# A change to a kernel

A Trainium2 kernel in raw Bass. Each change is traced through the code before it is run; then its result is given, and at the end why.

## The inputs

From the reference program:

~~~python
kernel_name = 'mk_rec_standalone_d1_rec_r8_9c95ec'
~~~

The reference program's inputs, by name, type and shape:

~~~text
r_keys: float32 [2048, 200, 64]
r_queries: float32 [2048, 1, 64]
r_mask: int32 [2048, 200]
L0_rec_W1: float32 [256, 80]
L0_rec_b1: float32 [80]
L0_rec_alpha1: float32 [80]
L0_rec_g1: float32 [80]
L0_rec_be1: float32 [80]
L0_rec_W2: float32 [80, 40]
L0_rec_b2: float32 [40]
L0_rec_alpha2: float32 [40]
L0_rec_g2: float32 [40]
L0_rec_be2: float32 [40]
L0_rec_W3: float32 [40, 1]
L0_rec_b3: float32 [1]
L0_rec_alpha3: float32 [1]
L0_rec_g3: float32 [1]
L0_rec_be3: float32 [1]
~~~

## The kernel

This version passes the check below.

~~~python
from contextlib import ExitStack
import concourse.bass as bass
from concourse import mybir
F32 = mybir.dt.float32
I32 = mybir.dt.int32
ALU = mybir.AluOpType
ACT = mybir.ActivationFunctionType
P = 128
BATCHES, TOKENS, E = 2048, 200, 64
H1, H2 = 80, 40
EPS = 1e-8
TINY = 2.0 ** -40
BANK = 512
GROUPS = BATCHES // 8
COLS = 4 * TOKENS
RING = 4
BLOCKS = GROUPS // RING
MAIN = 64
REST = H1 - MAIN
MCOLS = 2 * H1
TILES_C = GROUPS // 2
FULL = 16
FULLS = TILES_C // FULL
RING_C = 4
UNITS = BATCHES // 32
RING_D = 4
POOL_B = 400
POOL_C = 240
CUT_B = 2 * COLS - POOL_B
CUT_C = 2 * COLS - POOL_C
X3_HALF = FULLS * TOKENS
CHUNKS = (96, 104)
CH = max(CHUNKS)
K_ID = 0
K_GA = K_ID + P
K_GB = K_GA + P
K_SA = K_GB + P
K_SB = K_SA + H1
K_G2 = K_SB + H1
K_S2 = K_G2 + P
K_G3 = K_S2 + 2 * H2
K_COLS = K_G3 + P
(Q_B1A, Q_B1B, Q_G1, Q_BE1, Q_AL1, Q_B2, Q_G2, Q_BE2, Q_AL2, Q_W3A, Q_W3B, Q_B3, Q_G3, Q_BE3,
 Q_AL3, Q_W2) = range(16)
Q_COLS = Q_W2 + H2
def mask_dice_attention(nc, keysT, keysU, queriesT, mask, w1, params, consts, x1_main, x1_rest, x2_dram, out):
    with ExitStack() as ctx:
        def sb(name, shape, dt=F32):
            return ctx.enter_context(nc.sbuf_tensor(name, shape, dt))
        def sem(name):
            return ctx.enter_context(nc.semaphore(name))
        def sems(name, n):
            return [sem(f"{name}{r}") for r in range(n)]
        psum = ctx.enter_context(nc.psum_tensor("psum", [P, 8, BANK], F32))
        con = sb("con", [P, K_COLS])
        par = sb("par", [P, Q_COLS])
        w1s = sb("w1s", [P, 4, H1])
        wA = sb("wA", [P, H1])
        wArest = sb("wArest", [P, 2 * REST])
        wB = sb("wB", [P, MCOLS])
        wD = sb("wD", [P, MCOLS])
        tmp = sb("tmp", [P, 16])
        w2d = sb("w2d", [P, 64])
        w3z = sb("w3z", [P, 62])
        sc1 = sb("sc1", [P, 4])
        sc2 = sb("sc2", [P, 4])
        sc3 = sb("sc3", [P, 4])
        n_ad = max(RING * (COLS + 4 * MCOLS + COLS) + 2 * 2 * TOKENS + 2 * (GROUPS * 4) + GROUPS
                   + 6 * (2 * GROUPS + GROUPS // 2),
                   RING_D * 2 * 4 * BANK + 2 * (BATCHES + 32) + RING_D * 2 * 64 + 2 * RING_D * BANK)
        n_bc = max(RING * (2 * 2 * COLS + COLS) + 12 * GROUPS,
                   2 * RING_C * 2 * COLS + 3 * FULLS * 2 * TOKENS)
        arena_ad = sb("arena_ad", [P, n_ad])
        arena_bc = sb("arena_bc", [P, n_bc])
        def cutter(arena):
            at = [0]
            def cut(n):
                at[0] += n
                return arena[:, at[0] - n:at[0]]
            return cut
        cut = cutter(arena_ad)
        keysA = cut(RING * COLS).rearrange("p (r n) -> p r n", r=RING)
        wM = cut(RING * 4 * MCOLS).rearrange("p (r j m) -> p r j m", r=RING, j=4)
        xMain = cut(RING * COLS).rearrange("p (r n) -> p r n", r=RING)
        xRest = cut(2 * 2 * TOKENS).rearrange("p (r n) -> p r n", r=2)
        qT = cut(GROUPS * 4)
        cMain = cut(GROUPS * 4)
        cRest = cut(GROUPS)
        stMain = cut(6 * 2 * GROUPS)
        stRest = cut(6 * GROUPS // 2)
        cut = cutter(arena_ad)
        keysD = cut(RING_D * 2 * 4 * BANK).rearrange("p (r c t n) -> p r c t n", r=RING_D, c=2, t=4)
        sT = cut(2 * (BATCHES + 32)).rearrange("p (c n) -> p c n", c=2)
        sU = cut(RING_D * 2 * 64).rearrange("p (r c n) -> p r c n", r=RING_D, c=2)
        oD = cut(2 * RING_D * BANK).rearrange("p (s u n) -> p s u n", s=2, u=RING_D)
        cut = cutter(arena_bc)
        x1 = cut(RING * 2 * COLS).rearrange("p (r n) -> p r n", r=RING)
        h1 = cut(RING * 2 * COLS).rearrange("p (r n) -> p r n", r=RING)
        x2 = cut(RING * COLS).rearrange("p (r n) -> p r n", r=RING)
        st2 = cut(12 * GROUPS)
        cut = cutter(arena_bc)
        x2c = cut(RING_C * 2 * COLS).rearrange("p (r g n) -> p r g n", r=RING_C, g=2)
        x3 = cut(FULLS * 2 * TOKENS)
        s3 = cut(FULLS * 2 * TOKENS)
        maskF = cut(FULLS * 2 * TOKENS)
        maskI = s3.bitcast(I32)
        p2 = cut(RING_C * 2 * COLS).rearrange("p (r n) -> p r n", r=RING_C)
        st3 = sb("st3", [P, 6 * FULLS])
        const_loaded = sem("const_loaded")
        keysA_loaded = sems("keysA_loaded", RING)
        x1main_stored = sems("x1main_stored", RING)
        x1rest_stored = sems("x1rest_stored", 2)
        x1_loaded = sems("x1_loaded", RING)
        x2_stored = sems("x2_stored", RING)
        x2c_loaded = sems("x2c_loaded", RING_C)
        mask_loaded = sem("mask_loaded")
        keysD_loaded = sems("keysD_loaded", RING_D)
        out_stored = sems("out_stored", 2)
        small = sem("small")
        setup_done = sem("setup_done")
        c_ready = sem("c_ready")
        wM_built = sems("wM_built", RING)
        wM_scaled = sems("wM_scaled", RING)
        x1_done = sems("x1_done", RING)
        main_out = sems("main_out", 2)
        rest_out = sems("rest_out", 2)
        st_main_done = sems("st_main_done", RING)
        st_rest_done = sems("st_rest_done", 2)
        stat_in = sem("stat_in")
        stat_sum = sem("stat_sum")
        root_in = sem("root_in")
        root_out = sem("root_out")
        dice_ready = sem("dice_ready")
        p1_ready = sems("p1_ready", RING)
        h1_ready = sems("h1_ready", RING)
        y1_ready = sems("y1_ready", RING)
        pool_b = sem("pool_b")
        x2_done = sems("x2_done", RING)
        x2_out = sems("x2_out", RING)
        st2_done = sems("st2_done", RING)
        p2_ready = sems("p2_ready", RING_C)
        h2_ready = sems("h2_ready", RING_C)
        y2_ready = sems("y2_ready", RING_C)
        pool_c = sem("pool_c")
        mask_ready = sem("mask_ready")
        xm_ready = sem("xm_ready")
        x3_done = sems("x3_done", RING_C)
        x3_out = sem("x3_out")
        p3_ready = sem("p3_ready")
        s_ready = sem("s_ready")
        sT_done = sem("sT_done")
        sT_out = sems("sT_out", 2)
        sU_ready = sems("sU_ready", RING_D)
        o_done = sems("o_done", RING_D)
        o_out = sems("o_out", RING_D)
        def wait_reuse(eng, s, n):
            if not (isinstance(n, int) and n == 0):
                eng.wait_ge(s, n)
        block = ctx.enter_context(nc.Block())
        @block.sync
        def _(sp):
            sp.dma_start(con[:, :], consts).then_inc(const_loaded, 16)
            sp.dma_start(par[:, :], params).then_inc(const_loaded, 16)
            w1_v = w1.rearrange("(i e) c -> e i c", i=4)
            for h in range(2):
                sp.dma_start(w1s[64 * h:64 * h + 64, :, :], w1_v).then_inc(const_loaded, 16)
            sp.dma_start(qT, queriesT).then_inc(const_loaded, 16)
            def load_keys(i, r):
                sp.dma_start(keysA[:, r, :], keysT[bass.ds(RING * i + r, 1), :, :]
                             .rearrange("a p n -> (a p) n")).then_inc(keysA_loaded[r], 16)
            def store_x1(i, r):
                sp.wait_ge(main_out[r % 2], 2 * i + (r // 2 + 1))
                sp.dma_start(x1_main[bass.ds(RING * i + r, 1), :, :].rearrange("a p n -> (a p) n"),
                             xMain[:, r, :]).then_inc(x1main_stored[r], 16)
                if r % 2:
                    b = r // 2
                    sp.wait_ge(rest_out[b], i + 1)
                    sp.dma_start(x1_rest[bass.ds(2 * i + b, 1), :, :].rearrange("a p n -> (a p) n"),
                                 xRest[:, b, :]).then_inc(x1rest_stored[b], 16)
            for r in range(RING):
                load_keys(0, r)
            with sp.Fori(1, BLOCKS) as i:
                for r in range(RING):
                    sp.wait_ge(x1_done[r], i)
                    load_keys(i, r)
                    store_x1(i - 1, r)
            for r in range(RING):
                store_x1(BLOCKS - 1, r)
            for r in range(RING):
                sp.wait_ge(x1main_stored[r], 16 * BLOCKS)
            for b in range(2):
                sp.wait_ge(x1rest_stored[b], 16 * BLOCKS)
            def load_x1(i, r):
                sp.dma_start(x1[0:MAIN, r, :].rearrange("c (h n) -> c h n", h=2),
                             x1_main[bass.ds(RING * i + r, 1), :, :]
                             .rearrange("a (h c) n -> (a c) h n", h=2)).then_inc(x1_loaded[r], 16)
                g = r % 2
                rest = x1_rest[bass.ds(2 * i + r // 2, 1), :, g * TOKENS:(g + 1) * TOKENS]
                for h in range(2):
                    sp.dma_start(x1[MAIN:H1, r, h * COLS:(h + 1) * COLS].rearrange("c (j t) -> c j t", j=4),
                                 rest.rearrange("a (j h c) t -> h (a c) j t", j=4, h=2)[h]
                                 ).then_inc(x1_loaded[r], 16)
            def store_x2(i, r):
                sp.wait_ge(x2_out[r], i + 1)
                for h in range(2):
                    sp.dma_start(x2_dram[bass.ds(RING * i + r, 1), h * H2:(h + 1) * H2, :]
                                 .rearrange("a c n -> (a c) n"),
                                 x2[64 * h:64 * h + H2, r, :]).then_inc(x2_stored[r], 16)
            for r in range(RING):
                load_x1(0, r)
            with sp.Fori(1, BLOCKS) as i:
                for r in range(RING):
                    sp.wait_ge(x2_done[r], i)
                    load_x1(i, r)
                    store_x2(i - 1, r)
            for r in range(RING):
                store_x2(BLOCKS - 1, r)
            for r in range(RING):
                sp.wait_ge(x2_stored[r], 32 * BLOCKS)
                sp.wait_ge(st2_done[r], BLOCKS)
            sp.dma_start(maskI, mask).then_inc(mask_loaded, 16)
            def load_x2(F, t):
                sp.dma_start(x2c[0:2 * H2, t % RING_C, :, :],
                             x2_dram[bass.ds(2 * (FULL * F + t), 2), :, :].rearrange("g c n -> c g n")
                             ).then_inc(x2c_loaded[t % RING_C], 16)
            def load_unit(i, r):
                for c, n in enumerate(CHUNKS):
                    sp.dma_start(keysD[0:n, r, c, :, :],
                                 keysU[bass.ds(RING_D * i + r, 1), c * CHUNKS[0]:c * CHUNKS[0] + n, :, :]
                                 .rearrange("a p t n -> (a p) t n")).then_inc(keysD_loaded[r], 16)
            for t in range(RING_C):
                load_x2(0, t)
            for r in range(RING_D):
                load_unit(0, r)
            for t in range(RING_C, FULL):
                sp.wait_ge(x3_done[t % RING_C], t // RING_C)
                load_x2(0, t)
            with sp.Fori(1, FULLS) as F:
                for t in range(FULL):
                    sp.wait_ge(x3_done[t % RING_C], (FULL // RING_C) * F + t // RING_C)
                    load_x2(F, t)
            def store_out(i, s):
                for b in range(8):
                    sp.dma_start(out[bass.ds(RING_D * i, RING_D), :, b, :].rearrange("u t e -> t u e"),
                                 oD[b:b + 97:32, s, :, E * b:E * b + E]).then_inc(out_stored[s], 16)
            def blocks_d(i, s):
                for r in range(RING_D):
                    sp.wait_ge(o_done[r], i)
                    load_unit(i, r)
                for r in range(RING_D):
                    sp.wait_ge(o_out[r], i)
                store_out(i - 1, s)
            n_d = UNITS // RING_D
            with sp.Fori(0, n_d // 2 - 1) as i2:
                blocks_d(2 * i2 + 1, 0)
                blocks_d(2 * i2 + 2, 1)
            blocks_d(n_d - 1, 0)
            for r in range(RING_D):
                sp.wait_ge(o_out[r], n_d)
            store_out(n_d - 1, 1)
            for s in range(2):
                sp.wait_ge(out_stored[s], 16 * 8 * (n_d // 2))
        @block.gpsimd
        def _(pool):
            pool.wait_ge(setup_done, 1)
            def add_wB(i, r):
                pool.wait_ge(wM_scaled[r], i + 1)
                pool.tensor_tensor(wM[:, r, :, :], wM[:, r, :, :],
                                   wB[:, :].unsqueeze(1).broadcast_to([P, 4, MCOLS]),
                                   ALU.add).then_inc(wM_built[r], 1)
            with pool.Fori(0, BLOCKS) as i:
                for r in range(RING):
                    add_wB(i, r)
            beta1 = sc1[0:H1, 2:3].broadcast_to([H1, POOL_B])
            def gate1_pool(i, r):
                pool.wait_ge(p1_ready[r], i + 1)
                y = h1[0:H1, r, CUT_B:]
                pool.tensor_tensor(y, y, beta1, ALU.add).then_inc(pool_b, 1)
                pool.wait_ge(pool_b, RING * i + (r + 1))
                pool.tensor_tensor(y, y, x1[0:H1, r, CUT_B:], ALU.mult).then_inc(y1_ready[r], 1)
            with pool.Fori(0, BLOCKS) as i:
                for r in range(RING):
                    gate1_pool(i, r)
            beta2 = sc2[0:2 * H2, 2:3].broadcast_to([2 * H2, POOL_C])
            pool.wait_ge(mask_loaded, 16)
            pool.tensor_scalar(maskF, maskI, -1.0, 1.0, ALU.mult, ALU.add).then_inc(mask_ready, 1)
            with pool.Fori(0, FULLS) as F:
                for t in range(FULL):
                    q = t % RING_C
                    pool.wait_ge(p2_ready[q], (FULL // RING_C) * F + (t // RING_C + 1))
                    y = p2[0:2 * H2, q, CUT_C:]
                    pool.tensor_tensor(y, y, beta2, ALU.add).then_inc(pool_c, 1)
                    pool.wait_ge(pool_c, FULL * F + (t + 1))
                    pool.tensor_tensor(y, y, x2c[0:2 * H2, q, 1, CUT_C - COLS:], ALU.mult
                                       ).then_inc(y2_ready[q], 1)
            pool.wait_ge(x3_out, FULLS)
            pool.wait_ge(mask_ready, 1)
            for n in range(2):
                pool.tensor_tensor(maskF[:, n * X3_HALF:(n + 1) * X3_HALF], maskF[:, n * X3_HALF:(n + 1) * X3_HALF],
                                   x3[:, n * X3_HALF:(n + 1) * X3_HALF], ALU.mult).then_inc(xm_ready, 1)
        @block.tensor
        def _(pe):
            pe.wait_ge(setup_done, 1)
            half = GROUPS * 2
            for n in range(2):
                for h in range(2):
                    rows = slice(64 * h, 64 * h + 64)
                    pe.matmul(psum[rows, n, 0:half], wA[rows, 0:MAIN], qT[rows, n * half:(n + 1) * half],
                              start=True, stop=True)
            qj = qT.rearrange("p (g j) -> p j g", j=4)
            for j in range(4):
                last = pe.matmul(psum[32 * j:32 * j + 32, 2, 0:GROUPS], wArest[:, :], qj[:, j, :],
                                 start=True, stop=True)
            last.then_inc(c_ready, 1)
            pe.wait_ge(small, SMALL_C)
            def x1_group(i, r):
                s, b = r % 2, r // 2
                pe.wait_ge(keysA_loaded[r], 16 * i + 16)
                wait_reuse(pe, main_out[s], 2 * i + r // 2)
                if s == 0:
                    wait_reuse(pe, rest_out[b], i)
                pe.wait_ge(wM_built[r], i + 1)
                for j in range(4):
                    c = (j % 2) * TOKENS
                    pe.matmul(psum[:, 2 * s + j // 2, c:c + TOKENS], wM[:, r, j, 0:2 * MAIN],
                              keysA[:, r, j * TOKENS:(j + 1) * TOKENS], start=True, stop=True)
                for j in range(4):
                    last = pe.matmul(psum[32 * j:32 * j + 32, 4 + b, s * TOKENS:(s + 1) * TOKENS],
                                     wM[:, r, j, 2 * MAIN:MCOLS], keysA[:, r, j * TOKENS:(j + 1) * TOKENS],
                                     start=True, stop=True)
                last.then_inc(x1_done[r], 1)
            for r in range(RING):
                x1_group(0, r)
            with pe.Fori(1, BLOCKS) as i:
                for r in range(RING):
                    x1_group(i, r)
            def averages(step, outs):
                pe.wait_ge(stat_in, step)
                for col, terms in outs:
                    for n, (k, m, v) in enumerate(terms):
                        last = pe.matmul(psum[0:m, 6, col:col + 1], con[:, k:k + m], tmp[:, v:v + 1],
                                         start=(n == 0), stop=(n == len(terms) - 1))
                last.then_inc(stat_sum, 1)
            averages(1, [(0, [(K_GA, P, 0)]), (3, [(K_GB, P, 2)])])
            averages(2, [(1, [(K_SA, H1, 0), (K_SB, H1, 2)]), (2, [(K_SA, H1, 4), (K_SB, H1, 6)])])
            pe.wait_ge(dice_ready, 1)
            def x2_group(i, r):
                wait_reuse(pe, x2_out[r], i)
                pe.wait_ge(h1_ready[r], i + 1)
                for a in range(2):
                    for h in range(2):
                        c = h * COLS + a * (COLS // 2)
                        if c + COLS // 2 > CUT_B and a == 1:
                            pe.wait_ge(y1_ready[r], i + 1)
                        last = pe.matmul(psum[64 * h:64 * h + 64, 2 * r + a, 0:COLS // 2], w2d[0:H1, :],
                                         h1[0:H1, r, c:c + COLS // 2], start=True, stop=True)
                last.then_inc(x2_done[r], 1)
            for r in range(RING):
                x2_group(0, r)
            with pe.Fori(1, BLOCKS) as i:
                for r in range(RING):
                    x2_group(i, r)
            averages(3, [(0, [(K_G2, P, 0)])])
            averages(4, [(1, [(K_S2, 2 * H2, 0)]), (2, [(K_S2, 2 * H2, 4)])])
            pe.wait_ge(dice_ready, 2)
            def x3_full(F):
                wait_reuse(pe, x3_out, F)
                for t in range(FULL):
                    q = t % RING_C
                    pe.wait_ge(h2_ready[q], (FULL // RING_C) * F + (t // RING_C + 1))
                    for g in range(2):
                        for a in range(2):
                            ct = 2 * g + a
                            c = g * COLS + a * 2 * TOKENS
                            if ct == 3:
                                pe.wait_ge(y2_ready[q], (FULL // RING_C) * F + (t // RING_C + 1))
                            last = pe.matmul(psum[32 * ct:32 * ct + 32, 0, 0:2 * TOKENS],
                                             w3z[0:2 * H2, 30 - 2 * t:62 - 2 * t],
                                             p2[0:2 * H2, q, c:c + 2 * TOKENS],
                                             start=(t == 0), stop=(t == FULL - 1))
                    last.then_inc(x3_done[q], 1)
            x3_full(0)
            with pe.Fori(1, FULLS) as F:
                x3_full(F)
            averages(5, [(0, [(K_G3, P, 0)])])
            averages(6, [(1, [(K_G3, P, 4)])])
            for n in range(FULLS):
                pe.wait_ge(s_ready, n + 1)
                if n >= 2:
                    pe.wait_ge(sT_out[0], n)
                    pe.wait_ge(sT_out[1], n - 1)
                for par_ in range(2):
                    c0 = (2 * n + par_) * TOKENS
                    for c, m in enumerate(CHUNKS):
                        last = pe.transpose(psum[0:m, c + 2 * (n % 2), par_ * P:(par_ + 1) * P],
                                            s3[:, c0:c0 + m], con[:, K_ID:K_ID + P])
                        c0 += m
                last.then_inc(sT_done, 1)
            def unit_sums(i, r):
                pe.wait_ge(keysD_loaded[r], 32 * i + 32)
                wait_reuse(pe, o_out[r], i)
                pe.wait_ge(sU_ready[r], i + 1)
                for c, n in enumerate(CHUNKS):
                    for t in range(4):
                        last = pe.matmul(psum[32 * t:32 * t + 32, 4 + r, :], sU[0:n, r, c, 8 * t:8 * t + 32],
                                         keysD[0:n, r, c, t, :], start=(c == 0), stop=(c == 1))
                last.then_inc(o_done[r], 1)
            for r in range(RING_D):
                unit_sums(0, r)
            with pe.Fori(1, UNITS // RING_D) as i:
                for r in range(RING_D):
                    unit_sums(i, r)
        @block.scalar
        def _(act):
            def root(n):
                act.wait_ge(root_in, n)
                act.activation(tmp[:, 9:10], tmp[:, 8:9], ACT.Sqrt).then_inc(root_out, 1)
            def scale_wD(i, r):
                wait_reuse(act, x1_done[r], i)
                act.wait_ge(setup_done, 1)
                for j in range(4):
                    last = act.activation(wM[:, r, j, :], wD[:, :], ACT.Identity, bias=0.0,
                                          scale=qT[:, bass.ds(4 * RING * i + 4 * r + j, 1)])
                last.then_inc(wM_scaled[r], 1)
            for r in range(RING):
                scale_wD(0, r)
            with act.Fori(1, BLOCKS) as i:
                for r in range(RING):
                    scale_wD(i, r)
            root(1)
            act.wait_ge(dice_ready, 1)
            def sigmoid1(i, r):
                act.wait_ge(x1_loaded[r], 48 * i + 48)
                wait_reuse(act, x2_done[r], i)
                act.activation(h1[0:H1, r, :], x1[0:H1, r, :], ACT.Sigmoid, bias=sc1[0:H1, 1:2],
                               scale=sc1[0:H1, 0:1]).then_inc(p1_ready[r], 1)
            def x2_from_psum(i, r):
                act.wait_ge(x2_done[r], i + 1)
                wait_reuse(act, x2_stored[r], 32 * i)
                wait_reuse(act, st2_done[r], i)
                act.activation(x2[:, r, :].rearrange("p (a n) -> p a n", a=2),
                               psum[:, 2 * r:2 * r + 2, 0:COLS // 2], ACT.Identity,
                               bias=par[:, Q_B2:Q_B2 + 1]).then_inc(x2_out[r], 1)
            for r in range(RING):
                sigmoid1(0, r)
                if r >= 2:
                    x2_from_psum(0, r - 2)
            with act.Fori(1, BLOCKS) as i:
                for r in range(RING):
                    sigmoid1(i, r)
                    x2_from_psum(i if r >= 2 else i - 1, (r - 2) % RING)
            for r in (2, 3):
                x2_from_psum(BLOCKS - 1, r)
            root(2)
            act.wait_ge(dice_ready, 2)
            def sigmoid2(F):
                for t in range(FULL):
                    q = t % RING_C
                    act.wait_ge(x2c_loaded[q], 16 * ((FULL // RING_C) * F + (t // RING_C + 1)))
                    wait_reuse(act, x3_done[q], (FULL // RING_C) * F + t // RING_C)
                    act.activation(p2[0:2 * H2, q, :], x2c[0:2 * H2, q, :, :].rearrange("p g n -> p (g n)"),
                                   ACT.Sigmoid, bias=sc2[0:2 * H2, 1:2], scale=sc2[0:2 * H2, 0:1]
                                   ).then_inc(p2_ready[q], 1)
            sigmoid2(0)
            with act.Fori(1, FULLS) as F:
                sigmoid2(F)
            root(3)
            act.wait_ge(dice_ready, 3)
            act.wait_ge(mask_ready, 1)
            for n in range(4):
                part = slice(n * X3_HALF // 2, (n + 1) * X3_HALF // 2)
                act.activation(s3[:, part], x3[:, part], ACT.Sigmoid, bias=sc3[:, 1:2], scale=sc3[:, 0:1]
                               ).then_inc(p3_ready, 1)
            m = CHUNKS[1]
            for n in range(FULLS):
                act.wait_ge(sT_done, n + 1)
                act.copy(sT[0:m, 1, 2 * P * n:2 * P * (n + 1)], psum[0:m, 1 + 2 * (n % 2), 0:2 * P]
                         ).then_inc(sT_out[1], 1)
            act.wait_ge(sT_out[0], FULLS + 1)
            act.wait_ge(sT_out[1], FULLS)
            def unit_scores(i, r):
                wait_reuse(act, o_done[r], i)
                act.wait_ge(dice_ready, 3)
                for c, n in enumerate(CHUNKS):
                    last = act.copy(sU[0:n, r, c, 0:56], sT[0:n, c, bass.ds(32 * (RING_D * i + r), 56)])
                last.then_inc(sU_ready[r], 1)
            for r in range(RING_D):
                unit_scores(0, r)
            with act.Fori(1, UNITS // RING_D) as i:
                for r in range(RING_D):
                    unit_scores(i, r)
        @block.vector
        def _(v):
            steps = [0]
            def link(ins):
                steps[0] += 1
                ins.then_inc(small, 1)
                v.wait_ge(small, steps[0])
            def col(k, rows=P):
                return tmp[0:rows, k:k + 1]
            v.wait_ge(const_loaded, 80)
            for t in (wB, wD, wArest, w2d, w3z, tmp):
                link(v.memset(t[:, :], 0.0))
            link(v.tensor_tensor(wA[:, :], w1s[:, 0, :], w1s[:, 2, :], ALU.add))
            for h in range(2):
                rows, main, at = slice(64 * h, 64 * h + 64), MAIN * h, REST * h
                link(v.tensor_copy(wArest[rows, at:at + REST], wA[rows, MAIN:H1]))
                for a, b, n in ((main, 0, MAIN), (2 * MAIN + at, MAIN, REST)):
                    link(v.tensor_tensor(wB[rows, a:a + n], w1s[rows, 1, b:b + n], w1s[rows, 2, b:b + n],
                                         ALU.subtract))
                    link(v.tensor_copy(wD[rows, a:a + n], w1s[rows, 3, b:b + n]))
            v.memset(tmp[:, 15:16], 0.0).then_inc(setup_done, 1)
            v.wait_ge(c_ready, 1)
            link(v.tensor_scalar(cMain.rearrange("p (a n) -> p a n", a=2), psum[:, 0:2, 0:2 * GROUPS],
                                 par[:, Q_B1A:Q_B1A + 1], None, ALU.add))
            link(v.tensor_scalar(cRest, psum[:, 2, 0:GROUPS], par[:, Q_B1B:Q_B1B + 1], None, ALU.add))
            assert steps[0] == SMALL_C
            def stats_main(i, r):
                v.wait_ge(main_out[r % 2], 2 * i + (r // 2 + 1))
                for a in range(2):
                    last = v.bn_stats(stMain[:, bass.ds(12 * (RING * i + r) + 6 * a, 6)],
                                      xMain[:, r, a * 2 * TOKENS:(a + 1) * 2 * TOKENS])
                last.then_inc(st_main_done[r], 1)
            def block_a(i):
                for r in range(RING):
                    s, b = r % 2, r // 2
                    wait_reuse(v, x1main_stored[r], 16 * i)
                    wait_reuse(v, st_main_done[r], i)
                    v.wait_ge(x1_done[r], i + 1)
                    c = cMain[:, bass.ds(4 * (RING * i + r), 4)].rearrange("p (a j) -> p a j", a=2)
                    v.tensor_tensor(xMain[:, r, :].rearrange("p (a j t) -> p a j t", a=2, j=2),
                                    psum[:, 2 * s:2 * s + 2, 0:2 * TOKENS].rearrange("p a (j t) -> p a j t", j=2),
                                    c.unsqueeze(3).broadcast_to([P, 2, 2, TOKENS]),
                                    ALU.add).then_inc(main_out[s], 1)
                    if s == 1:
                        wait_reuse(v, x1rest_stored[b], 16 * i)
                        wait_reuse(v, st_rest_done[b], i)
                        c = cRest[:, bass.ds(RING * i + 2 * b, 2)]
                        v.tensor_tensor(xRest[:, b, :].rearrange("p (g t) -> p g t", g=2),
                                        psum[:, 4 + b, 0:2 * TOKENS].rearrange("p (g t) -> p g t", g=2),
                                        c.unsqueeze(2).broadcast_to([P, 2, TOKENS]),
                                        ALU.add).then_inc(rest_out[b], 1)
                    if r:
                        stats_main(i, r - 1)
                stats_main(i, RING - 1)
                for b in range(2):
                    v.wait_ge(rest_out[b], i + 1)
                    v.bn_stats(stRest[:, bass.ds(12 * i + 6 * b, 6)], xRest[:, b, :]
                               ).then_inc(st_rest_done[b], 1)
            block_a(0)
            with v.Fori(1, BLOCKS) as i:
                block_a(i)
            def finish(layer, gamma, beta, sc):
                link(v.tensor_scalar(col(8), col(8), EPS, None, ALU.add))
                v.memset(tmp[:, 15:16], 0.0).then_inc(root_in, 1)
                v.wait_ge(root_out, layer)
                link(v.reciprocal(col(11), col(9)))
                link(v.tensor_tensor(col(12), col(11), col(11), ALU.mult))
                link(v.tensor_tensor(col(12), col(12), col(8), ALU.mult))
                link(v.tensor_scalar(col(12), col(12), -0.5, 1.5, ALU.mult, ALU.add))
                link(v.tensor_tensor(col(11), col(11), col(12), ALU.mult))
                link(v.tensor_tensor(sc[:, 0:1], col(11), par[:, gamma:gamma + 1], ALU.mult))
                link(v.tensor_tensor(col(12), col(10), sc[:, 0:1], ALU.mult))
                link(v.tensor_tensor(sc[:, 1:2], par[:, beta:beta + 1], col(12), ALU.subtract))
            def guarded(alpha, sc):
                link(v.tensor_scalar(col(12), par[:, alpha:alpha + 1], -1.0, 1.0, ALU.mult, ALU.add))
                link(v.tensor_scalar(col(13), col(12), 0.0, TINY, ALU.is_equal, ALU.mult))
                link(v.tensor_tensor(col(12), col(12), col(13), ALU.add))
                link(v.reciprocal(col(13), col(12)))
                link(v.tensor_tensor(sc[:, 2:3], col(13), par[:, alpha:alpha + 1], ALU.mult))
            def signal(s):
                v.memset(tmp[:, 15:16], 0.0).then_inc(s, 1)
            def spread(src_mean, src_var, avg, dst):
                link(v.tensor_tensor(col(7), col(src_mean), psum[:, 6, avg:avg + 1], ALU.subtract))
                link(v.tensor_tensor(col(7), col(7), col(7), ALU.mult))
                link(v.tensor_tensor(col(dst), col(7), col(src_var), ALU.add))
            for r in range(RING):
                v.wait_ge(st_main_done[r], BLOCKS)
            for b in range(2):
                v.wait_ge(st_rest_done[b], BLOCKS)
            link(v.bn_aggr(tmp[:, 0:2], stMain))
            link(v.bn_aggr(tmp[:, 2:4], stRest))
            signal(stat_in)
            v.wait_ge(stat_sum, 1)
            spread(0, 1, 0, 4)
            spread(2, 3, 3, 6)
            signal(stat_in)
            v.wait_ge(stat_sum, 2)
            link(v.tensor_copy(col(10, H1), psum[0:H1, 6, 1:2]))
            link(v.tensor_copy(col(8, H1), psum[0:H1, 6, 2:3]))
            finish(1, Q_G1, Q_BE1, sc1)
            guarded(Q_AL1, sc1)
            link(v.tensor_scalar(w2d[0:H1, 0:H2], par[0:H1, Q_W2:Q_W2 + H2], tmp[0:H1, 12:13], None, ALU.mult))
            signal(dice_ready)
            c0 = CUT_B
            def gate1(i, r):
                v.wait_ge(p1_ready[r], i + 1)
                v.scalar_tensor_tensor(out=h1[0:H1, r, 0:c0], in0=h1[0:H1, r, 0:c0], scalar=sc1[0:H1, 2:3],
                                       in1=x1[0:H1, r, 0:c0], op0=ALU.add, op1=ALU.mult
                                       ).then_inc(h1_ready[r], 1)
            def stats_x2(i, r):
                v.wait_ge(x2_out[r], i + 1)
                for a in range(2):
                    last = v.bn_stats(st2[:, bass.ds(12 * (RING * i + r) + 6 * a, 6)],
                                      x2[:, r, a * 2 * TOKENS:(a + 1) * 2 * TOKENS])
                last.then_inc(st2_done[r], 1)
            for r in range(RING):
                gate1(0, r)
                if r >= 3:
                    stats_x2(0, r - 3)
            with v.Fori(1, BLOCKS) as i:
                for r in range(RING):
                    gate1(i, r)
                    stats_x2(i if r >= 3 else i - 1, (r - 3) % RING)
            for r in (1, 2, 3):
                stats_x2(BLOCKS - 1, r)
            for r in range(RING):
                v.wait_ge(st2_done[r], BLOCKS)
            link(v.bn_aggr(tmp[:, 0:2], st2))
            signal(stat_in)
            v.wait_ge(stat_sum, 3)
            spread(0, 1, 0, 4)
            signal(stat_in)
            v.wait_ge(stat_sum, 4)
            link(v.tensor_copy(col(10, 2 * H2), psum[0:2 * H2, 6, 1:2]))
            link(v.tensor_copy(col(8, 2 * H2), psum[0:2 * H2, 6, 2:3]))
            finish(2, Q_G2, Q_BE2, sc2)
            guarded(Q_AL2, sc2)
            link(v.tensor_scalar(w3z[0:2 * H2, 30:32], par[0:2 * H2, Q_W3A:Q_W3A + 2], tmp[0:2 * H2, 12:13],
                                 None, ALU.mult))
            signal(dice_ready)
            with v.Fori(0, FULLS) as F:
                for t in range(FULL):
                    q = t % RING_C
                    v.wait_ge(p2_ready[q], (FULL // RING_C) * F + (t // RING_C + 1))
                    v.scalar_tensor_tensor(out=p2[0:2 * H2, q, 0:CUT_C], in0=p2[0:2 * H2, q, 0:CUT_C],
                                           scalar=sc2[0:2 * H2, 2:3],
                                           in1=x2c[0:2 * H2, q, :, :].rearrange("p g n -> p (g n)")[:, 0:CUT_C],
                                           op0=ALU.add, op1=ALU.mult).then_inc(h2_ready[q], 1)
                v.wait_ge(x3_done[(FULL - 1) % RING_C], (FULL // RING_C) * F + FULL // RING_C)
                v.tensor_scalar(x3[:, bass.ds(2 * TOKENS * F, 2 * TOKENS)], psum[:, 0, 0:2 * TOKENS],
                                par[:, Q_B3:Q_B3 + 1], None, ALU.add).then_inc(x3_out, 1)
            v.wait_ge(x3_out, FULLS)
            for F in range(FULLS):
                link(v.bn_stats(st3[:, 6 * F:6 * F + 6], x3[:, 2 * TOKENS * F:2 * TOKENS * (F + 1)]))
            link(v.bn_aggr(tmp[:, 0:2], st3[:, :]))
            signal(stat_in)
            v.wait_ge(stat_sum, 5)
            link(v.tensor_copy(col(10), psum[:, 6, 0:1]))
            spread(0, 1, 0, 4)
            signal(stat_in)
            v.wait_ge(stat_sum, 6)
            link(v.tensor_copy(col(8), psum[:, 6, 1:2]))
            finish(3, Q_G3, Q_BE3, sc3)
            guarded(Q_AL3, sc3)
            signal(dice_ready)
            quarter = X3_HALF // 2
            for n in range(4):
                part = slice(n * quarter, (n + 1) * quarter)
                v.wait_ge(p3_ready, n + 1)
                v.wait_ge(xm_ready, n // 2 + 1)
                v.scalar_tensor_tensor(out=s3[:, part], in0=s3[:, part], scalar=sc3[:, 2:3], in1=maskF[:, part],
                                       op0=ALU.add, op1=ALU.mult).then_inc(s_ready, 2)
            m = CHUNKS[0]
            v.memset(sT[:, :, BATCHES:BATCHES + 32], 0.0).then_inc(sT_out[0], 1)
            for n in range(FULLS):
                v.wait_ge(sT_done, n + 1)
                v.tensor_copy(sT[0:m, 0, 2 * P * n:2 * P * (n + 1)], psum[0:m, 2 * (n % 2), 0:2 * P]
                              ).then_inc(sT_out[0], 1)
            def sums_out(i2, s):
                for r in range(RING_D):
                    if r == 0:
                        wait_reuse(v, out_stored[s], 16 * 8 * i2)
                    v.wait_ge(o_done[r], 2 * i2 + (s + 1))
                    v.tensor_scalar(oD[:, s, r, :], psum[:, 4 + r, :], tmp[:, 12:13], None, ALU.mult
                                    ).then_inc(o_out[r], 1)
            for s in range(2):
                sums_out(0, s)
            with v.Fori(1, UNITS // RING_D // 2) as i2:
                for s in range(2):
                    sums_out(i2, s)
SMALL_C = 19
def kernel(**inputs):
    import numpy as np
    import concourse.bacc as bacc
    from concourse.bass_utils import run_bass_kernel_spmd as run
    f32 = np.float32
    a = {k: np.asarray(v) for k, v in inputs.items()}
    w = {k[len("L0_rec_"):]: v for k, v in a.items() if k.startswith("L0_rec_")}
    keys, queries, mask = a["r_keys"], a["r_queries"], a["r_mask"]
    keysT = np.ascontiguousarray(keys.reshape(GROUPS, 2, 4, TOKENS, E).transpose(0, 1, 4, 2, 3)
                                 ).reshape(GROUPS, P, COLS)
    queriesT = np.ascontiguousarray(queries.reshape(GROUPS, 2, 4, E).transpose(1, 3, 0, 2)).reshape(P, 4 * GROUPS)
    order = (8, 16, 2, 2, 2, 2)
    keysU = np.ascontiguousarray(
        keys.reshape(*order, TOKENS, E).transpose(0, 5, 2, 4, 1, 3, 6, 7)
        .reshape(UNITS, 4, 8, TOKENS, E).transpose(0, 3, 1, 2, 4)).reshape(UNITS, TOKENS, 4, BANK)
    maskU = np.ascontiguousarray(mask.reshape(*order, TOKENS).transpose(2, 4, 1, 3, 0, 5, 6)
                                 ).reshape(P, FULLS * 2 * TOKENS)
    par = np.zeros((P, Q_COLS), f32)
    par[:, Q_B1A] = np.tile(w["b1"][:MAIN], 2)
    par[:, Q_B1B] = np.tile(w["b1"][MAIN:], 8)
    for at, name in ((Q_G1, "g1"), (Q_BE1, "be1"), (Q_AL1, "alpha1")):
        par[:H1, at] = w[name]
    for h in range(2):
        par[64 * h:64 * h + H2, Q_B2] = w["b2"]
        par[H2 * h:H2 * h + H2, Q_W3A + h] = w["W3"][:, 0]
    for at, name in ((Q_G2, "g2"), (Q_BE2, "be2"), (Q_AL2, "alpha2")):
        par[:2 * H2, at] = np.tile(w[name], 2)
    for at, name in ((Q_B3, "b3"), (Q_G3, "g3"), (Q_BE3, "be3"), (Q_AL3, "alpha3")):
        par[:, at] = np.tile(w[name], P)
    par[:H1, Q_W2:] = w["W2"]
    con = np.zeros((P, K_COLS), f32)
    p = np.arange(P)
    chA, chB = p % MAIN, MAIN + p % REST
    ch2 = np.where(p % 64 < H2, p % 64, -1 - p)
    con[:, K_ID:K_ID + P] = np.eye(P)
    con[:, K_GA:K_GA + P] = (chA[:, None] == chA) / 2
    con[:, K_GB:K_GB + P] = (chB[:, None] == chB) / 8
    con[:, K_SA:K_SA + H1] = (chA[:, None] == np.arange(H1)) / 2
    con[:, K_SB:K_SB + H1] = (chB[:, None] == np.arange(H1)) / 8
    con[:, K_G2:K_G2 + P] = (ch2[:, None] == ch2) / 2
    con[:, K_S2:K_S2 + 2 * H2] = (ch2[:, None] == np.arange(2 * H2) % H2) / 2
    con[:, K_G3:K_G3 + P] = 1 / P
    nc = bacc.Bacc("TRN2", target_bir_lowering=False, num_devices=1)
    arrays, args = {}, []
    for name, x in (("keysT", keysT), ("keysU", keysU), ("queriesT", queriesT), ("mask", maskU),
                    ("w1", w["W1"]), ("params", par), ("consts", con)):
        arrays[name] = np.ascontiguousarray(x)
        args.append(nc.dram_tensor(name, x.shape, mybir.dt.from_np(x.dtype), kind="ExternalInput").ap())
    args.append(nc.dram_tensor("x1_main", (GROUPS, P, COLS), F32, kind="Internal").ap())
    args.append(nc.dram_tensor("x1_rest", (GROUPS // 2, P, 2 * TOKENS), F32, kind="Internal").ap())
    args.append(nc.dram_tensor("x2_dram", (GROUPS, 2 * H2, COLS), F32, kind="Internal").ap())
    args.append(nc.dram_tensor("out", (UNITS, 4, 8, E), F32, kind="ExternalOutput").ap())
    mask_dice_attention(nc, *args)
    got = run(nc, [arrays], core_ids=[0]).results[0]["out"]
    return np.ascontiguousarray(got.reshape(8, 2, 2, 2, 16, 2, E).transpose(0, 4, 2, 5, 3, 1, 6)
                                ).reshape(BATCHES, 1, E)
~~~

## The check

Each version is built for the chip and then run in the instruction-level simulator with its race detector on. The run must end, and the outputs must be finite and agree with the reference within bounds. A version can fail by a data race, a semaphore race, a deadlock, NaN or inf, wrong values, a read of memory that it has not written, or a refusal by the build. The simulator fills memory that was never written with NaN and refuses most reads of bytes that still belong to an earlier tile.

## Change 1, to the kernel above

~~~diff
--- before.py
+++ after.py
@@ -15,6 +15,8 @@
 COLS = 4 * TOKENS
 RING = 4
 BLOCKS = GROUPS // RING
+RING_X = 8
+BLOCKS_X = GROUPS // RING_X
 MAIN = 64
 REST = H1 - MAIN
 MCOLS = 2 * H1
@@ -68,7 +70,7 @@
         n_ad = max(RING * (COLS + 4 * MCOLS + COLS) + 2 * 2 * TOKENS + 2 * (GROUPS * 4) + GROUPS
                    + 6 * (2 * GROUPS + GROUPS // 2),
                    RING_D * 2 * 4 * BANK + 2 * (BATCHES + 32) + RING_D * 2 * 64 + 2 * RING_D * BANK)
-        n_bc = max(RING * (2 * 2 * COLS + COLS) + 12 * GROUPS,
+        n_bc = max(RING * (2 * COLS + COLS) + 12 * GROUPS,
                    2 * RING_C * 2 * COLS + 3 * FULLS * 2 * TOKENS)
         arena_ad = sb("arena_ad", [P, n_ad])
         arena_bc = sb("arena_bc", [P, n_bc])
@@ -93,8 +95,8 @@
         sT = cut(2 * (BATCHES + 32)).rearrange("p (c n) -> p c n", c=2)
         sU = cut(RING_D * 2 * 64).rearrange("p (r c n) -> p r c n", r=RING_D, c=2)
         oD = cut(2 * RING_D * BANK).rearrange("p (s u n) -> p s u n", s=2, u=RING_D)
+        x1 = cutter(arena_ad)(RING_X * 2 * COLS).rearrange("p (r n) -> p r n", r=RING_X)
         cut = cutter(arena_bc)
-        x1 = cut(RING * 2 * COLS).rearrange("p (r n) -> p r n", r=RING)
         h1 = cut(RING * 2 * COLS).rearrange("p (r n) -> p r n", r=RING)
         x2 = cut(RING * COLS).rearrange("p (r n) -> p r n", r=RING)
         st2 = cut(12 * GROUPS)
@@ -110,7 +112,7 @@
         keysA_loaded = sems("keysA_loaded", RING)
         x1main_stored = sems("x1main_stored", RING)
         x1rest_stored = sems("x1rest_stored", 2)
-        x1_loaded = sems("x1_loaded", RING)
+        x1_loaded = sems("x1_loaded", RING_X)
         x2_stored = sems("x2_stored", RING)
         x2c_loaded = sems("x2c_loaded", RING_C)
         mask_loaded = sem("mask_loaded")
@@ -132,8 +134,8 @@
         root_out = sem("root_out")
         dice_ready = sem("dice_ready")
         p1_ready = sems("p1_ready", RING)
-        h1_ready = sems("h1_ready", RING)
-        y1_ready = sems("y1_ready", RING)
+        h1_ready = sems("h1_ready", RING_X)
+        y1_ready = sems("y1_ready", RING_X)
         pool_b = sem("pool_b")
         x2_done = sems("x2_done", RING)
         x2_out = sems("x2_out", RING)
@@ -190,31 +192,42 @@
                 sp.wait_ge(x1main_stored[r], 16 * BLOCKS)
             for b in range(2):
                 sp.wait_ge(x1rest_stored[b], 16 * BLOCKS)
+            for r in range(RING):
+                sp.wait_ge(st_main_done[r], BLOCKS)
             def load_x1(i, r):
                 sp.dma_start(x1[0:MAIN, r, :].rearrange("c (h n) -> c h n", h=2),
-                             x1_main[bass.ds(RING * i + r, 1), :, :]
+                             x1_main[bass.ds(RING_X * i + r, 1), :, :]
                              .rearrange("a (h c) n -> (a c) h n", h=2)).then_inc(x1_loaded[r], 16)
                 g = r % 2
-                rest = x1_rest[bass.ds(2 * i + r // 2, 1), :, g * TOKENS:(g + 1) * TOKENS]
+                rest = x1_rest[bass.ds(RING_X // 2 * i + r // 2, 1), :, g * TOKENS:(g + 1) * TOKENS]
                 for h in range(2):
                     sp.dma_start(x1[MAIN:H1, r, h * COLS:(h + 1) * COLS].rearrange("c (j t) -> c j t", j=4),
                                  rest.rearrange("a (j h c) t -> h (a c) j t", j=4, h=2)[h]
                                  ).then_inc(x1_loaded[r], 16)
             def store_x2(i, r):
-                sp.wait_ge(x2_out[r], i + 1)
+                sp.wait_ge(x2_out[r % RING], 2 * i + (r // RING + 1))
                 for h in range(2):
-                    sp.dma_start(x2_dram[bass.ds(RING * i + r, 1), h * H2:(h + 1) * H2, :]
+                    sp.dma_start(x2_dram[bass.ds(RING_X * i + r, 1), h * H2:(h + 1) * H2, :]
                                  .rearrange("a c n -> (a c) n"),
-                                 x2[64 * h:64 * h + H2, r, :]).then_inc(x2_stored[r], 16)
-            for r in range(RING):
+                                 x2[64 * h:64 * h + H2, r % RING, :]).then_inc(x2_stored[r % RING], 16)
+            def blocks_b(i, first):
+                for r in range(RING_X):
+                    sp.wait_ge(h1_ready[r], i)
+                    sp.wait_ge(y1_ready[r], i)
+                    load_x1(i, r)
+                    if r >= 2:
+                        store_x2(i - 1, r - 2)
+                    elif not first:
+                        store_x2(i - 2, r + RING_X - 2)
+            for r in range(RING_X):
                 load_x1(0, r)
-            with sp.Fori(1, BLOCKS) as i:
-                for r in range(RING):
-                    sp.wait_ge(x2_done[r], i)
-                    load_x1(i, r)
-                    store_x2(i - 1, r)
-            for r in range(RING):
-                store_x2(BLOCKS - 1, r)
+            blocks_b(1, True)
+            with sp.Fori(2, BLOCKS_X) as i:
+                blocks_b(i, False)
+            for r in (RING_X - 2, RING_X - 1):
+                store_x2(BLOCKS_X - 2, r)
+            for r in range(RING_X):
+                store_x2(BLOCKS_X - 1, r)
             for r in range(RING):
                 sp.wait_ge(x2_stored[r], 32 * BLOCKS)
                 sp.wait_ge(st2_done[r], BLOCKS)
@@ -273,13 +286,13 @@
                     add_wB(i, r)
             beta1 = sc1[0:H1, 2:3].broadcast_to([H1, POOL_B])
             def gate1_pool(i, r):
-                pool.wait_ge(p1_ready[r], i + 1)
-                y = h1[0:H1, r, CUT_B:]
+                pool.wait_ge(p1_ready[r % RING], 2 * i + (r // RING + 1))
+                y = h1[0:H1, r % RING, CUT_B:]
                 pool.tensor_tensor(y, y, beta1, ALU.add).then_inc(pool_b, 1)
-                pool.wait_ge(pool_b, RING * i + (r + 1))
+                pool.wait_ge(pool_b, RING_X * i + (r + 1))
                 pool.tensor_tensor(y, y, x1[0:H1, r, CUT_B:], ALU.mult).then_inc(y1_ready[r], 1)
-            with pool.Fori(0, BLOCKS) as i:
-                for r in range(RING):
+            with pool.Fori(0, BLOCKS_X) as i:
+                for r in range(RING_X):
                     gate1_pool(i, r)
             beta2 = sc2[0:2 * H2, 2:3].broadcast_to([2 * H2, POOL_C])
             pool.wait_ge(mask_loaded, 16)
@@ -341,27 +354,33 @@
                         last = pe.matmul(psum[0:m, 6, col:col + 1], con[:, k:k + m], tmp[:, v:v + 1],
                                          start=(n == 0), stop=(n == len(terms) - 1))
                 last.then_inc(stat_sum, 1)
+            def warm_up():
+                for _ in range(4):
+                    pe.matmul(psum[:, 7, :], con[:, 0:P], con[:, 0:BANK], start=True, stop=True)
             averages(1, [(0, [(K_GA, P, 0)]), (3, [(K_GB, P, 2)])])
             averages(2, [(1, [(K_SA, H1, 0), (K_SB, H1, 2)]), (2, [(K_SA, H1, 4), (K_SB, H1, 6)])])
+            warm_up()
             pe.wait_ge(dice_ready, 1)
             def x2_group(i, r):
-                wait_reuse(pe, x2_out[r], i)
+                q = r % RING
+                wait_reuse(pe, x2_out[q], 2 * i + r // RING)
                 pe.wait_ge(h1_ready[r], i + 1)
                 for a in range(2):
                     for h in range(2):
                         c = h * COLS + a * (COLS // 2)
-                        if c + COLS // 2 > CUT_B and a == 1:
+                        if c + COLS // 2 > CUT_B:
                             pe.wait_ge(y1_ready[r], i + 1)
-                        last = pe.matmul(psum[64 * h:64 * h + 64, 2 * r + a, 0:COLS // 2], w2d[0:H1, :],
-                                         h1[0:H1, r, c:c + COLS // 2], start=True, stop=True)
-                last.then_inc(x2_done[r], 1)
-            for r in range(RING):
+                        last = pe.matmul(psum[64 * h:64 * h + 64, 2 * q + a, 0:COLS // 2], w2d[0:H1, :],
+                                         h1[0:H1, q, c:c + COLS // 2], start=True, stop=True)
+                last.then_inc(x2_done[q], 1)
+            for r in range(RING_X):
                 x2_group(0, r)
-            with pe.Fori(1, BLOCKS) as i:
-                for r in range(RING):
+            with pe.Fori(1, BLOCKS_X) as i:
+                for r in range(RING_X):
                     x2_group(i, r)
             averages(3, [(0, [(K_G2, P, 0)])])
             averages(4, [(1, [(K_S2, 2 * H2, 0)]), (2, [(K_S2, 2 * H2, 4)])])
+            warm_up()
             pe.wait_ge(dice_ready, 2)
             def x3_full(F):
                 wait_reuse(pe, x3_out, F)
@@ -430,27 +449,29 @@
             root(1)
             act.wait_ge(dice_ready, 1)
             def sigmoid1(i, r):
+                q = r % RING
                 act.wait_ge(x1_loaded[r], 48 * i + 48)
-                wait_reuse(act, x2_done[r], i)
-                act.activation(h1[0:H1, r, :], x1[0:H1, r, :], ACT.Sigmoid, bias=sc1[0:H1, 1:2],
-                               scale=sc1[0:H1, 0:1]).then_inc(p1_ready[r], 1)
+                wait_reuse(act, x2_done[q], 2 * i + r // RING)
+                act.activation(h1[0:H1, q, :], x1[0:H1, r, :], ACT.Sigmoid, bias=sc1[0:H1, 1:2],
+                               scale=sc1[0:H1, 0:1]).then_inc(p1_ready[q], 1)
             def x2_from_psum(i, r):
-                act.wait_ge(x2_done[r], i + 1)
-                wait_reuse(act, x2_stored[r], 32 * i)
-                wait_reuse(act, st2_done[r], i)
-                act.activation(x2[:, r, :].rearrange("p (a n) -> p a n", a=2),
-                               psum[:, 2 * r:2 * r + 2, 0:COLS // 2], ACT.Identity,
-                               bias=par[:, Q_B2:Q_B2 + 1]).then_inc(x2_out[r], 1)
-            for r in range(RING):
+                q, use = r % RING, 2 * i + r // RING
+                act.wait_ge(x2_done[q], use + 1)
+                wait_reuse(act, x2_stored[q], 32 * use)
+                wait_reuse(act, st2_done[q], use)
+                act.activation(x2[:, q, :].rearrange("p (a n) -> p a n", a=2),
+                               psum[:, 2 * q:2 * q + 2, 0:COLS // 2], ACT.Identity,
+                               bias=par[:, Q_B2:Q_B2 + 1]).then_inc(x2_out[q], 1)
+            for r in range(RING_X):
                 sigmoid1(0, r)
                 if r >= 2:
                     x2_from_psum(0, r - 2)
-            with act.Fori(1, BLOCKS) as i:
-                for r in range(RING):
+            with act.Fori(1, BLOCKS_X) as i:
+                for r in range(RING_X):
                     sigmoid1(i, r)
-                    x2_from_psum(i if r >= 2 else i - 1, (r - 2) % RING)
-            for r in (2, 3):
-                x2_from_psum(BLOCKS - 1, r)
+                    x2_from_psum(i if r >= 2 else i - 1, (r - 2) % RING_X)
+            for r in (RING_X - 2, RING_X - 1):
+                x2_from_psum(BLOCKS_X - 1, r)
             root(2)
             act.wait_ge(dice_ready, 2)
             def sigmoid2(F):
@@ -594,26 +615,28 @@
             signal(dice_ready)
             c0 = CUT_B
             def gate1(i, r):
-                v.wait_ge(p1_ready[r], i + 1)
-                v.scalar_tensor_tensor(out=h1[0:H1, r, 0:c0], in0=h1[0:H1, r, 0:c0], scalar=sc1[0:H1, 2:3],
+                q = r % RING
+                v.wait_ge(p1_ready[q], 2 * i + (r // RING + 1))
+                v.scalar_tensor_tensor(out=h1[0:H1, q, 0:c0], in0=h1[0:H1, q, 0:c0], scalar=sc1[0:H1, 2:3],
                                        in1=x1[0:H1, r, 0:c0], op0=ALU.add, op1=ALU.mult
                                        ).then_inc(h1_ready[r], 1)
             def stats_x2(i, r):
-                v.wait_ge(x2_out[r], i + 1)
+                q = r % RING
+                v.wait_ge(x2_out[q], 2 * i + (r // RING + 1))
                 for a in range(2):
-                    last = v.bn_stats(st2[:, bass.ds(12 * (RING * i + r) + 6 * a, 6)],
-                                      x2[:, r, a * 2 * TOKENS:(a + 1) * 2 * TOKENS])
-                last.then_inc(st2_done[r], 1)
-            for r in range(RING):
+                    last = v.bn_stats(st2[:, bass.ds(12 * (RING_X * i + r) + 6 * a, 6)],
+                                      x2[:, q, a * 2 * TOKENS:(a + 1) * 2 * TOKENS])
+                last.then_inc(st2_done[q], 1)
+            for r in range(RING_X):
                 gate1(0, r)
                 if r >= 3:
                     stats_x2(0, r - 3)
-            with v.Fori(1, BLOCKS) as i:
-                for r in range(RING):
+            with v.Fori(1, BLOCKS_X) as i:
+                for r in range(RING_X):
                     gate1(i, r)
-                    stats_x2(i if r >= 3 else i - 1, (r - 3) % RING)
-            for r in (1, 2, 3):
-                stats_x2(BLOCKS - 1, r)
+                    stats_x2(i if r >= 3 else i - 1, (r - 3) % RING_X)
+            for r in (RING_X - 3, RING_X - 2, RING_X - 1):
+                stats_x2(BLOCKS_X - 1, r)
             for r in range(RING):
                 v.wait_ge(st2_done[r], BLOCKS)
             link(v.bn_aggr(tmp[:, 0:2], st2))
~~~

### Trace

1. The diff, in order.
- `RING_X = 8` and `BLOCKS_X = 32` are added.
- The x1 term of `n_bc` shrinks.
- `x1` moves from `arena_bc` to a fresh cut at the start of `arena_ad`, with 8 slots. `h1`, `x2` and `st2` slide to the front of `arena_bc`.
- `x1_loaded`, `h1_ready` and `y1_ready` get 8 semaphores.
- SP gains waits on `st_main_done`. `load_x1`, `store_x2` and the block loop are rewritten.
- GpSimd `gate1_pool` is re-indexed.
- PE gets `warm_up` into bank 7, and `x2_group` is re-indexed.
- ScalarE `sigmoid1` and `x2_from_psum` are re-indexed.
- VectorE `gate1` and `stats_x2` are re-indexed.

2. Sizes. GROUPS = 256, COLS = 800, BLOCKS = 64, FULLS = 8. `n_ad` stays at max(15904, 25152) = 25152. `n_bc` is max(9600 + 3072, 12800 + 9600) = 22400. The new `x1` needs 8·1600 = 12800 columns, so it fits. Nothing runs out of bounds.

3. Phase A columns in `arena_ad`: keysA 0–3200, wM 3200–5760, xMain 5760–8960, xRest 8960–9760, qT 9760–10784, cMain 10784–11808, cRest 11808–12064, stMain 12064–15136, stRest 15136–15904. The new x1 spans 0–12800 on partitions 0–79. It therefore lies over all of keysA through cRest and over the first 736 columns of stMain.

4. Are keysA, wM, qT and cMain finished with when the loads begin? SP has waited for `x1main_stored[r]` at 16·64. Those stores follow `main_out`, which follows `x1_done`, so the matmuls and the builds of wM are over. The `main_out` producer also read cMain, and `rest_out` covers cRest through `x1rest_stored`. xMain's other reader is `stats_main`, which the new `sp.wait_ge(st_main_done[r], BLOCKS)` covers. These regions close.

5. Is xRest finished with? Its readers are the stores and `v.bn_stats(stRest[...], xRest[:, b, :])`, which increments `st_rest_done[b]`. In `block_a` that bn_stats is issued after `stats_main(i, RING - 1)`, so the last `st_main_done[3]` increment comes before it. SP waits on `st_main_done` and `x1rest_stored`, never on `st_rest_done`. Slot 5 of x1 is columns 8000–9600 and slot 6 is 9600–11200; both overlap xRest. On the last trip (i = 63), `load_x1(0, 5)` can write xRest while bn_stats reads it. Nothing orders the two.

6. Is stMain finished with? Its last reader is `link(v.bn_aggr(tmp[:, 0:2], stMain))`, issued after VectorE has waited for `st_main_done` and `st_rest_done`. SP can pass the same `st_main_done` value of 64 without waiting for bn_aggr. `load_x1(0, 7)` writes columns 11200–12800; its second half covers 12000–12800, hence stMain 12064–12800 on partitions 0–79. The first dependence of SP on anything after bn_aggr is `h1_ready[0]` in `blocks_b(1, True)`, but all eight initial `load_x1(0, r)` are issued before it. The read and the DMA write are unordered. If the DMA landed first, the averages would take in x1 values.

7. The sliding of `arena_bc`: h1 is 0–6400, x2 6400–9600, st2 9600–12672. The later layout has x2c 0–6400, x3 6400–9600, s3 9600–12800. `sp.dma_start(maskI, mask)` writes s3 after waits on `x2_stored` and `st2_done`. VectorE's `v.bn_aggr(tmp[:, 0:2], st2)` comes after those same `st2_done` values, and SP does not wait for it. In the earlier layout st2 sat at 16000–19072, under p2, which ScalarE writes only after `dice_ready` 2. The new placement makes another unordered pair.

8. Could the SP rewrite deadlock? In `blocks_b(1, True)`, r = 2 issues `store_x2(0, 0)` after `h1_ready[2]`. ScalarE's `x2_from_psum(0, 4)` needs `x2_stored[0]` at 32, which that store supplies. `sigmoid1(0, 7)` comes directly after `x2_from_psum(0, 4)`'s step, so SP's wait on `h1_ready[7]` can be met. On a middle trip, `sigmoid1(i, r)` needs at most the store seven groups back, while SP trails by about three. At the end slots 6 and 7 of block 30 are stored, then all of block 31. The counts reach 32·64 on each `x2_stored`. No cycle appears.

9. Is the reuse of x1 slots sound within phase B? `load_x1(i, r)` waits for `h1_ready[r]` and `y1_ready[r]` at i. `gate1` and `gate1_pool` are the last readers, and both follow the sigmoid through `p1_ready`. `x1_loaded[r]` climbs 48 a use, from three DMAs. For h1, `x2_done[q]` at 2i + r // 4 gives 1 for group 4 and 2 for group 8, matching its previous use. Closed.

10. `warm_up` writes bank 7, with `con[:, 0:512]` inside 880 columns. The first call comes while VectorE reads bank 6; the Trainium skill's PSUM page puts collisions at one bank and quadrant, so a different bank is clean. The second call follows `stat_in` 4, after the last ScalarE read of bank 7. In `x2_group` the test `c + 400 > 1200` still holds only for c = 1200. These close.

11. Weighing: the loads over xRest and stMain, and later the mask over st2, are write-against-read pairs with no semaphore path between them, present on every schedule. The earliest is the x1 load over phase A statistics. Values may well come out right in time order, but the race detector works on ordering. A data race is expected.

Verdict before the run: it fails with a data race (chance of passing: 3 in 100).

### Result

The version failed with a data race.

~~~text
RaceCondition: Single-core race (core 0)
WRITE(arena_ad) without proper synchronization with prior op READ(arena_ad) which is DVE instruction #1043, but this WRITE is only synchronized with DVE instructions through #1042. The current op is SDMA packets on HWDGE queue of SP (qSPDynamicHW) engines 0,1,2,3,4,5,6,7,8,9,10,11,12,13,14,15 (#660 on engine 0).
Prior Instruction I-2623 : DVE BNStats out=[dt.float32@arena_ad_set:R[DVE_tmp_2630][[25152, 128], [1, 6]]] in=[dt.float32@arena_ad_set+8960:[[25152, 128], [1, 400]]]  update:S[st_rest_done0]++1
Current Instruction I-189 :  SP DMACopy out=[dt.float32@arena_ad_set+8000:[[25152, 64], [800, 2], [1, 800]]] in=[dt.float32@x1_main_set+512000:[[800, 64], [51200, 2], [1, 800]]] queue=qSPDynamicHW mode=Copy oob_is_err=True cce_op=AluOpType.bypass single_packet=False ant_dge_precooked=False  update:S[x1_loaded5]+=16
~~~

## Trying a fix

Step 5 found it: the read at 8960 is `xRest[:, 0, :]`, signalled by `st_rest_done0`; the write at 8000, signalled by `x1_loaded5`, is slot 5. SP is ordered only through DVE #1042, not #1043. Steps 6 and 7 need cures too: `stat_in` 1 and 3 follow the two aggregations.

~~~diff
--- before.py
+++ after.py
@@ -193,6 +193,5 @@
             for b in range(2):
                 sp.wait_ge(x1rest_stored[b], 16 * BLOCKS)
-            for r in range(RING):
-                sp.wait_ge(st_main_done[r], BLOCKS)
+            sp.wait_ge(stat_in, 1)
             def load_x1(i, r):
                 sp.dma_start(x1[0:MAIN, r, :].rearrange("c (h n) -> c h n", h=2),
@@ -232,4 +231,5 @@
                 sp.wait_ge(x2_stored[r], 32 * BLOCKS)
                 sp.wait_ge(st2_done[r], BLOCKS)
+            sp.wait_ge(stat_in, 3)
             sp.dma_start(maskI, mask).then_inc(mask_loaded, 16)
             def load_x2(F, t):
~~~

VectorE signals `stat_in` 1 only after waiting for all main and rest statistics and for both linked aggregations, so one wait covers xMain, xRest and stMain. Count 3 follows the aggregation of st2, before the mask lands there. Neither signal needs an SP operation issued after its wait, and each later increment follows the counted ones through `stat_sum`. The remaining risk is a hidden fault in the eight-slot loops or in `warm_up`; their counts recount cleanly. Chance of passing: 90 in 100.

The patched version passed the check.

The run confirms that the two `stat_in` waits cure the pair named and leave no other fault in the check; the patched version was not run on a chip. Neither wait was tested alone. Slots 0 to 4 now wait for aggregations whose inputs they do not touch, and the `x2c` loads, issued after the mask, now wait for the aggregation of `st2` too, so that overlap is given up. The first wait could stand just before slot 5's load instead if the `st_main_done` waits that the patch removed were kept ahead of slot 3's load, since slots 3 and 4 reach `xMain` (5760–8960).

## Why change 1 failed

The rule, from the message, is that a write must be synchronised with the prior read. A count that an earlier instruction signals says nothing of a read issued after it. In the kernel before, `x1` was in `arena_bc`, so no early load reached `xRest`.

On a chip the hazard is real: the skill overview calls unsynced concurrent access to the same memory a real hazard. But fifteen DMAs of slots 0–4 are issued first, so whether the short read would lose is not run.

The trace in hindsight. The forecast of a data race was right, and step 5 decided it. Step 8's "SP trails by about three" also holds: `store_x2(i - 1, r - 2)` follows `h1_ready[r]`, so before any sigmoid the newest store that SP can have issued is three groups back, and no cycle arises.

The further pairs of steps 6 and 7 are not named by the message. The patched version orders both before it ran, so no run shows either by itself; they rest on the code.

To carry over. When a buffer is moved over another phase's memory, list every reader of each covered range and check that the first write over that range is ordered after each of them, by the reader's own last signal or by a signal that follows it. Include readers issued after the signal already waited for.
